# A change to a kernel

A Trainium2 kernel in raw Bass. Each change is traced through the code before it is run; then its result is given, and at the end why.

## The inputs

From the reference program:

~~~python
kernel_name = 'mk_gnn_ffn_d1_gnn_r8_ab80e1'
~~~

The reference program's inputs, by name, type and shape:

~~~text
x: float32 [12500, 256]
src: int32 [212500]
dst: int32 [212500]
edge_weight: float32 [212500]
L0_gnn_W: float32 [256, 256]
L0_gnn_b: float32 [256]
L0_ffn_Wr: float32 [256, 8]
L0_ffn_br: float32 [8]
L0_ffn_W1: float32 [8, 256, 256]
L0_ffn_b1: float32 [8, 256]
L0_ffn_g1: float32 [8, 256]
L0_ffn_be1: float32 [8, 256]
L0_ffn_m1: float32 [8, 256]
L0_ffn_v1: float32 [8, 256]
L0_ffn_W2: float32 [8, 256, 256]
L0_ffn_b2: float32 [8, 256]
L0_ffn_g2: float32 [8, 256]
L0_ffn_be2: float32 [8, 256]
L0_ffn_m2: float32 [8, 256]
L0_ffn_v2: float32 [8, 256]
L0_ffn_Wo: float32 [8, 256, 256]
L0_ffn_bo: float32 [8, 256]
~~~

## The kernel

This version passes the check below. Parts that the changes do not touch are left out, as marked.

~~~python
from contextlib import ExitStack
import concourse.bass as bass
from concourse import mybir
F32 = mybir.dt.float32
F32R = mybir.dt.float32r
I32 = mybir.dt.int32
ALU = mybir.AluOpType
ACT = mybir.ActivationFunctionType
AX_X = mybir.AxisListType.X
P = 128
D = 256
KT = D // P
E = 8
N = 12500
NE = 212500
NT = 125
TILES = N // NT
GT = 4
GN = GT * NT
G = TILES // GT
C = 18
WIN = C * P
PC = 3
PT = C // PC
PG = PT * GT
PS = PG // E
GR = 6
SR = 3
AHEAD = 2
LEAD = PG + PG // 2
ROWS = 125
COLS = NE // ROWS
SE = 125
SELF = -(-(N - NT + WIN) // P)
XN = 5
XC = N // NT // XN
XB = 8
LN_EPS = 1e-5
BN_EPS = 1e-3
NPAR = 5
def gnn_experts(nc, x, src, dst, edge_weight, W, b, Wr, br, W1, b1, g1, be1, m1, v1,
                W2, b2, g2, be2, m2, v2, Wo, bo, out):
    xn_table = nc.dram_tensor("xn_table", [N, D], F32).ap()
    sum_table = nc.dram_tensor("sum_table", [N + P, D], F32).ap()
    self_src = nc.dram_tensor("self_src", [NE], I32).ap()
    self_dst = nc.dram_tensor("self_dst", [NE], I32).ap()
    self_w = nc.dram_tensor("self_w", [NE], F32).ap()
    with ExitStack() as ctx:
        def sb(name, shape, dt=F32):
            return ctx.enter_context(nc.sbuf_tensor(name, shape, dt))
        def sem(name):
            return ctx.enter_context(nc.semaphore(name))
        with ExitStack() as early:
            xbuf = early.enter_context(nc.sbuf_tensor("xbuf", [P, XB, XN * D], F32))
            dstrows = early.enter_context(nc.sbuf_tensor("dstrows", [P, COLS], I32))
            below = early.enter_context(nc.sbuf_tensor("below", [P, COLS], F32))
            dst_all = early.enter_context(nc.sbuf_tensor("dst_all", [ROWS, COLS], I32))
            next_i = early.enter_context(nc.sbuf_tensor("next_i", [ROWS, 1], I32))
            start_row = early.enter_context(nc.sbuf_tensor("start_row", [1, 2, TILES + 1], F32))
            self_i = early.enter_context(nc.sbuf_tensor("self_i", [P, 2, SELF], I32))
            self_f = early.enter_context(nc.sbuf_tensor("self_f", [P, SELF], F32))
            part_i = early.enter_context(nc.sbuf_tensor("part_i", [P, 1], I32))
            edge_i = early.enter_context(nc.sbuf_tensor("edge_i", [SE, 3], I32))
            edge_w = early.enter_context(nc.sbuf_tensor("edge_w", [SE, 1], F32))
            dst_row = early.enter_context(nc.sbuf_tensor("dst_row", [SE, SE], I32))
            same = early.enter_context(nc.sbuf_tensor("same", [SE, 4, SE], F32))
            edge_f = early.enter_context(nc.sbuf_tensor("edge_f", [SE, 8], F32))
            node_i = early.enter_context(nc.sbuf_tensor("node_i", [P, NT], I32))
            thr_i = early.enter_context(nc.sbuf_tensor("thr_i", [P, TILES], I32))
            thrp_i = early.enter_context(nc.sbuf_tensor("thrp_i", [P, 1], I32))
            row_hit = early.enter_context(nc.sbuf_tensor("row_hit", [P, TILES], F32))
            bn_row = [early.enter_context(nc.sbuf_tensor(f"bn_row{n}", [NPAR * E * KT, P], F32)) for n in (1, 2)]
            bn_col = [early.enter_context(nc.sbuf_tensor(f"bn_col{n}", [P, NPAR * E * KT], F32)) for n in (1, 2)]
# ... lines 74 to 103 left out
        with ExitStack() as early:
            hot = early.enter_context(nc.sbuf_tensor("hot", [P, SR, PC, NT], F32))
# ... lines 106 to 122 left out
        with ExitStack() as early:
            b_row = early.enter_context(nc.sbuf_tensor("b_row", [1, D], F32))
            b_half = early.enter_context(nc.sbuf_tensor("b_half", [1, 2, D], F32R))
            bo_sb = early.enter_context(nc.sbuf_tensor("bo_sb", [E, D], F32))
            bo_half = early.enter_context(nc.sbuf_tensor("bo_half", [E, 2, D], F32R))
# ... lines 128 to 132 left out
        def ps(name):
            return ctx.enter_context(nc.psum_tensor(name, [P, 512], F32))
# ... lines 135 to 138 left out
        ps_mix = ps("ps_mix")
# ... lines 140 to 175 left out
        s_aggn = sem("agg_copied")
# ... lines 177 to 192 left out
        s_bo = sem("bo_product_done")
        s_boy = sem("bo_added")
        s_l1 = sem("layer1_done")
        s_h1 = sem("h1_hi_done")
# ... lines 197 to 201 left out
        s_y = sem("y_added")
        s_out = sem("y_stored")
        BODY_STEPS = 16
# ... lines 205 to 219 left out
        FULL, NO_SECOND, LAST = (True, True, True), (True, False, True), (False, False, False)
        def has_pieces(parts, s):
            return parts[0] if s < E // 2 else parts[1]
        def gathered_count(g, r):
            return 16 * PC * (PG // GR) * g + 16 * PC * (r // GR + 1)
        def split_count(g, s, u):
            return PS * (E * g + s) + u + 1
# ... lines 227 to 232 left out
            def load_x(c):
                if c >= XB:
                    sp.wait_ge(s_xout[c % XB], 16 * (c // XB))
                sp.dma_start(xbuf[0:NT, c % XB, :], x_v[:, c * XN * D:(c + 1) * XN * D]).then_inc(s_xin[c % XB], 16)
# ... lines 237 to 252 left out
            def load_lists(start, i, lists):
                for to, of in zip((idx, win_dst, win_w), lists):
                    sp.dma_start(to[:, i, :], of[bass.ds(start, WIN)].rearrange("(p c) -> p c", c=C)
                                 ).then_inc(s_win[i], 16)
            def start_of(tile):
                return sp.value_load(starts[0:1, bass.ds(tile, 1)], min_val=0, max_val=NE - WIN)
# ... lines 259 to 279 left out
                def load_edges(first):
                    edges = bass.ds(first, SE)
                    for to, of in ((edge_i[:, 0:1], src), (edge_i[:, 1:2], dst), (edge_w[:], edge_weight)):
                        sp.dma_start(to, of[edges].rearrange("(p o) -> p o", o=1)).then_inc(s_gin, 16)
                    sp.dma_start(dst_row[:], dst[edges].unsqueeze(0).broadcast_to([SE, SE])).then_inc(s_gin, 16)
# ... lines 285 to 295 left out
            def load_window(tile, i):
                start = start_of(tile)
                with sp.If(general_sp > 0):
                    load_lists(start, i, (self_src, self_dst, self_w))
                with sp.Else():
                    load_lists(start, i, (src, dst, edge_weight))
# ... lines 302 to 314 left out
            def load_x1(g):
                sp.dma_start(x1[:], x_t[bass.ds(g, 1)].rearrange("o p t d -> (o p) t d")).then_inc(s_x1in, 16)
# ... lines 317 to 320 left out
            def store_y(g):
                sp.wait_ge(s_y, GT * E * g + GT * E)
                sp.dma_start(out_t[bass.ds(g, 1)].rearrange("o p t d -> (o p) t d"), y).then_inc(s_out, 16)
            def body(g, parts, first=False):
                for s in range(0, E, 2):
                    if s == 2 and not first:
                        store_y(g - 1)
                    if parts == FULL:
                        tile = 2 + AHEAD + s // 2
                        sp.wait_ge(s_piece, PT * GT * g + PT * (tile + 1))
                        load_window(GT * g + GT + tile, tile % GT)
                    if parts[2] and s == 2:
                        sp.wait_ge(s_y, GT * E * g + GT)
                        load_x1(g + 1)
# ... lines 335 to 412 left out
            def deviations(n, half, wanted):
                act.wait_ge(s_var, wanted)
                nc.scalar.activation(small[0:NT, half, 3, 0:n], small[0:NT, half, 2, 0:n], ACT.Sqrt,
                                     bias=eps[0:NT, 0:1]).then_inc(s_dev, 1)
# ... lines 417 to 437 left out
            def weights_hi(n):
                act.wait_ge(s_wraw[n % 2], 16 * (n // 2 + 1))
                if n == 0:
                    nc.scalar.copy(gw_hi[:].rearrange("p k d -> p (k d)"), nat[:, 0, 0:KT * D]).then_inc(s_whi, 1)
                    return
                layer, pair = divmod(n - 1, 4)
                nc.scalar.copy(w_hi[layer][:, 2 * pair:2 * pair + 2].rearrange("p e k d -> p (e k d)"),
                               nat[:, n % 2, :]).then_inc(s_whi, 1)
            def copy_agg(tile, i):
                act.wait_ge(s_piece, PT * tile + PT)
                nc.scalar.copy(agg[:, i, :], ps_agg[0:NT, i % 2 * D:(i % 2 + 1) * D]).then_inc(s_aggn, 1)
            def rows_hi_of(q, r, gathered):
                i, u = r // PT % GT, r % PT
                act.wait_ge(s_gath[r % GR], gathered)
                act.wait_ge(s_piece, q - SR + 1)
                for c in range(PC):
                    k = u * PC + c
                    last = nc.scalar.activation(rows_hi[:, r % SR, c, :], gath[:, r % GR, c, :], ACT.Copy,
                                                scale=win_w[:, i, k:k + 1])
                last.then_inc(s_rhi, 1)
            def slot_rows_hi(g, s, us=range(PS)):
                for u in us:
                    r = LEAD + PS * s + u
                    rows_hi_of(PG * g + r, r, gathered_count(g, r))
            def split_hi(g, done, hi, out_sem, k):
                act.wait_ge(done, KT * g + k + 1)
                nc.scalar.copy(hi[:, k, :], ps_mix[:, 0:GN]).then_inc(out_sem, 1)
# ... lines 465 to 498 left out
                def copy_done(s):
                    if has_pieces(parts, s) and s % 2 == 1:
                        i = (s // 2 + 2) % GT
                        if i == 0:
                            act.wait_ge(s_ta, KT * g + 2 * KT)
                        copy_agg(GT * g + GT + 2 + s // 2, i)
# ... lines 505 to 510 left out
                    def rows(n):
                        for of, u in now[:n]:
                            slot_rows_hi(g, of, [u])
                        del now[:n]
# ... lines 515 to 546 left out
        def _(dve):
            steps = [0]
            def setup(ins):
                ins.then_inc(s_setup, 1)
                steps[0] += 1
                dve.wait_ge(s_setup, steps[0])
# ... lines 553 to 564 left out
            def layer_norm_stats(n, half, src_of, link):
                for m in range(n):
                    last = v.bn_stats(stat[0:NT, m, :], src_of(m))
                link(last)
                st = stat[0:NT, 0:n, :]
                sm = [small[0:NT, half, q, 0:n] for q in range(4)]
                v.tensor_tensor(sm[0], st[:, :, 1], st[:, :, 4], ALU.add)
                v.tensor_tensor(sm[1], st[:, :, 1], st[:, :, 4], ALU.subtract)
                link(v.tensor_tensor(sm[2], st[:, :, 2], st[:, :, 5], ALU.add))
                link(v.scalar_tensor_tensor(sm[3], sm[1], 0.25, sm[1], ALU.mult, ALU.mult))
                return v.scalar_tensor_tensor(sm[2], sm[2], 1.0 / D, sm[3], ALU.mult, ALU.add)
            def layer_norm_affine(n, half, j, link):
                sm = [small[0:NT, half, q, 0:n] for q in range(4)]
                link(v.reciprocal(affine[0:NT, 0, j:j + n], sm[3]))
                return v.scalar_tensor_tensor(affine[0:NT, 1, j:j + n], sm[0], -0.5, affine[0:NT, 0, j:j + n],
                                              ALU.mult, ALU.mult)
# ... lines 581 to 643 left out
                dve.wait_ge(s_starts, 1)
                v.tensor_copy(starts[:], thr_i[0:1, :]).then_inc(s_gstarts, 1)
                v.tensor_copy(edge_f[:, 0:1], part_i[0:SE, :]).then_inc(s_gstep, 1)
                dve.wait_ge(s_gstep, 1)
                v.tensor_scalar(same[:, 0, :], node_f[0:SE, 0:SE], edge_f[:, 0:1], None, ALU.is_lt)
                v.tensor_scalar(edge_f[:, 1:2], edge_f[:, 0:1], float(N), None, ALU.add).then_inc(s_gstep, 1)
                dve.wait_ge(s_gstep, 2)
                with dve.Fori(0, NE // SE) as c:
                    done = [0]
                    def glink(ins):
                        ins.then_inc(s_gloop, 1)
                        done[0] += 1
                        dve.wait_ge(s_gloop, c * 6 + done[0])
                    dve.wait_ge(s_gin, c * 64 + 64)
                    glink(v.tensor_copy(edge_f[:, 2:3], edge_i[:, 1:2]))
                    glink(v.tensor_scalar(same[:, 1, :], dst_row[:], edge_f[:, 2:3], None, ALU.is_equal))
                    v.tensor_scalar(same[:, 2, :], dst_row[:], edge_f[:, 2:3], edge_w[:], ALU.is_equal, ALU.mult)
                    glink(v.tensor_tensor(same[:, 3, :], same[:, 1, :], same[:, 0, :], ALU.mult))
                    glink(v.tensor_reduce(edge_f[:, 3:4], same[:, 3, :], AX_X, ALU.max))
                    glink(v.tensor_tensor(edge_f[:, 4:5], edge_f[:, 1:2], edge_f[:, 2:3], ALU.subtract))
                    glink(v.tensor_tensor(edge_f[:, 5:6], edge_f[:, 4:5], edge_f[:, 3:4], ALU.mult))
                    v.tensor_tensor(edge_i[:, 2:3], edge_f[:, 5:6], edge_f[:, 2:3], ALU.add).then_inc(s_gsame, 1)
                    dve.wait_ge(s_gmm, c + 1)
                    v.tensor_copy(gath[0:SE, 1, 0, :], ps_mix[0:SE, 0:D]).then_inc(s_gsum, 1)
                    assert done[0] == 6
            def stage(g, tile, i):
                dve.wait_ge(s_win[i], 48 * g + 48)
                return v.tensor_scalar(rel[:, i, :], win_dst[:, i, :], thr_f[:, bass.ds(tile, 1)], None, ALU.subtract)
            def onehot_weighted(q, r):
                i, u = r // PT % GT, r % PT
                dve.wait_ge(s_piece, q - SR + 1) if not (isinstance(q, int) and q < SR) else None
                for c in range(PC):
                    k = u * PC + c
                    last = v.tensor_scalar(hot[:, r % SR, c, :], node_f[:], rel[:, i, k:k + 1],
                                           win_w[:, i, k:k + 1], ALU.is_equal, ALU.mult)
                last.then_inc(s_hot, 1)
            def onehot_of_split(q, r):
                i, u = r // PT % GT, r % PT
                dve.wait_ge(s_piece, q - SR + 1)
                v.tensor_tensor(hot_r[:, r % SR, :, :], node_f[:].unsqueeze(1).broadcast_to([P, PC, NT]),
                                rel[:, i, u * PC:(u + 1) * PC].unsqueeze(2).broadcast_to([P, PC, NT]),
                                ALU.is_equal).then_inc(s_hot, 1)
            def rows_lo_of(r, c, split):
                i, k = r // PT % GT, r % PT * PC + c
                if c == 0:
                    dve.wait_ge(s_rhi, split)
                last = v.scalar_tensor_tensor(rows_lo[:, r % SR, c, :], gath[:, r % GR, c, :],
                                              win_w[:, i, k:k + 1], rows_hi[:, r % SR, c, :].bitcast(F32),
                                              ALU.mult, ALU.subtract)
                if c == PC - 1:
                    last.then_inc(s_rlo, 1)
            def slot_steps(g, s):
                steps = [(onehot_of_split, (PG * g + LEAD + PS * s + u, LEAD + PS * s + u)) for u in range(PS)]
                return steps + [(rows_lo_of, (LEAD + PS * s + u, c, split_count(g, s, u)))
                                for u in range(PS) for c in range(PC)]
            def run(steps, count):
                for step, args in steps[:count]:
                    step(*args)
                del steps[:count]
            def lo_half(lo, whole, hi, lo_done):
                v.tensor_tensor(lo, whole, hi.bitcast(F32), ALU.subtract).then_inc(lo_done, 1)
            def add_x1(g, i):
                dve.wait_ge(s_wp, 2 * g + i + 1)
                v.tensor_tensor(x1[:, 2 * i:2 * i + 2, :], ps_mix[0:NT, :].rearrange("p (t d) -> p t d", t=2),
                                x1[:, 2 * i:2 * i + 2, :], ALU.add).then_inc(s_x1, 1)
            def norm(g):
                if not (isinstance(g, int) and g == 0):
                    dve.wait_ge(s_t2, KT * g)
                for i in range(GT):
                    last = v.tensor_scalar(xn2[:, i, :], x1[:, i, :], affine[0:NT, 0, i:i + 1],
                                           affine[0:NT, 1, i:i + 1], ALU.mult, ALU.add)
                last.then_inc(s_xn2, 1)
            weights_left = list(range(13))
            def split_weights():
                n = weights_left.pop(0)
                dve.wait_ge(s_whi, n + 1)
                if n == 0:
                    lo_half(gw_lo[:].rearrange("p k d -> p (k d)"), nat[:, 0, 0:KT * D],
                            gw_hi[:].rearrange("p k d -> p (k d)"), s_wlo)
                    return
                layer, pair = divmod(n - 1, 4)
                lo_half(w_lo[layer][:, 2 * pair:2 * pair + 2].rearrange("p e k d -> p (e k d)"), nat[:, n % 2, :],
                        w_hi[layer][:, 2 * pair:2 * pair + 2].rearrange("p e k d -> p (e k d)"), s_wlo)
            def pieces(tiles):
                for tile in tiles:
                    setup(stage(tile // GT, tile, tile % GT))
                    for u in range(PT):
                        onehot_weighted(tile * PT + u, tile * PT + u)
                        if weights_left and u < 3:
                            split_weights()
            pieces(range(GT))
            for k in range(KT):
                dve.wait_ge(s_tahi, k + 1)
                lo_half(agg_lo[:, k, :], ps_mix[:, 0:GN], agg_hi[:, k, :], s_talo)
            pieces(range(GT, GT + 1))
            dve.wait_ge(s_x1in, 16)
            for i in range(2):
                add_x1(0, i)
            dve.wait_ge(s_x1, 2)
            layer_norm_stats(GT, 0, lambda m: x1[:, m, :], setup).then_inc(s_var, 1)
            dve.wait_ge(s_dev, XC + 1)
            setup(layer_norm_affine(GT, 0, 0, setup))
            norm(0)
            pieces(range(GT + 1, GT + 2))
            setup(stage(1, GT + 2, 2))
            for k in range(KT):
                dve.wait_ge(s_x2hi, k + 1)
                lo_half(x2_lo[:, k, :], ps_mix[:, 0:GN], x2_hi[:, k, :], s_x2lo)
            run(slot_steps(0, 0), PS + PS * PC)
            def add_y(g, e, half, first=False):
                if e == 0 and half == 0 and not first:
                    dve.wait_ge(s_out, 16 * g)
                dve.wait_ge(s_l3, GT * (E * g + e) + 2 * half + 2)
                for i in range(2 * half, 2 * half + 2):
                    into = x1[:, i, :] if e == 0 else y[:, i, :]
                    v.scalar_tensor_tensor(y[:, i, :], ps_y[half][0:NT, i % 2 * D:(i % 2 + 1) * D],
                                           probs[:, i, e:e + 1], into, ALU.mult, ALU.add).then_inc(s_y, 1)
            def body(g, parts, base, first=False):
                done = [0]
                def link(ins):
                    ins.then_inc(s_step, 1)
                    done[0] += 1
                    dve.wait_ge(s_step, base + done[0])
                def link_after(ins, other_steps, count):
                    ins.then_inc(s_step, 1)
                    done[0] += 1
                    run(other_steps, count)
                    dve.wait_ge(s_step, base + done[0])
                def hidden_lo(s, layer, k):
                    hi, lo, hi_done, lo_done = ((h1_hi, h1_lo, s_h1, s_h1lo), (h2_hi, h2_lo, s_h2, s_h2lo))[layer]
                    dve.wait_ge(hi_done, KT * (E * g + s) + k + 1)
                    lo_half(lo[:, k, :], h_full[:, k, :], hi[:, k, :], lo_done)
                def softmax_shift():
                    dve.wait_ge(s_lg, g + 1)
                    if not first:
                        dve.wait_ge(s_y, GT * E * g)
                    halves = ps_mix[0:NT, 0:GT * 2 * E].rearrange("p (t h e) -> p t h e", h=2, e=E)
                    bias = br_all[:].unsqueeze(1).broadcast_to([NT, GT, E])
                    link(v.tensor_tensor(probs[:], halves[:, :, 0, :], bias, ALU.add))
                    link(v.tensor_tensor(probs[:], halves[:, :, 1, :], probs[:], ALU.add))
                    link(v.tensor_reduce(psmall[:, 0, :], probs[:], AX_X, ALU.max))
                    v.tensor_tensor(probs[:], probs[:], psmall[:, 0, :].unsqueeze(2).broadcast_to([NT, GT, E]),
                                    ALU.subtract).then_inc(s_lgs, 1)
                def softmax_sums(steps):
                    dve.wait_ge(s_exp, g + 1)
                    link_after(v.tensor_reduce(psmall[:, 1, :], probs[:], AX_X, ALU.add), steps, 1)
                    link_after(v.reciprocal(psmall[:, 1, :], psmall[:, 1, :]), steps, 1)
                def softmax_scale():
                    link(v.tensor_tensor(probs[:], probs[:], psmall[:, 1, :].unsqueeze(2).broadcast_to([NT, GT, E]),
                                         ALU.mult))
                    link(v.tensor_copy(probs_hi[:], probs[:]))
                    v.tensor_copy(probs_three[:, :, 0, :], probs_hi[:].bitcast(F32))
                    v.tensor_copy(probs_three[:, :, 2, :], probs_hi[:].bitcast(F32))
                    v.tensor_tensor(probs_three[:, :, 1, :], probs[:], probs_hi[:].bitcast(F32),
                                    ALU.subtract).then_inc(s_prob, 1)
                def add_bo(i):
                    dve.wait_ge(s_bo, 2 * g + i + 1)
                    dve.wait_ge(s_y, GT * E * g + (i + 1) * GT)
                    v.tensor_tensor(y[:, 2 * i:2 * i + 2, :], ps_mix[0:NT, :].rearrange("p (t d) -> p t d", t=2),
                                    y[:, 2 * i:2 * i + 2, :], ALU.add).then_inc(s_boy, 1)
                def sum_steps(s):
                    if not (parts == FULL if s == E else has_pieces(parts, s)):
                        return []
                    if s % 2 == 0:
                        tile = 2 + s // 2
                        link(stage(g + 1 + tile // GT, GT * g + GT + tile, tile % GT))
                    return slot_steps(g, s)
                def lo_of_agg(k):
                    dve.wait_ge(s_tahi, KT * g + KT + k + 1)
                    lo_half(agg_lo[:, k, :], ps_mix[:, 0:GN], agg_hi[:, k, :], s_talo)
                def lo_of_x2(k):
                    dve.wait_ge(s_x2hi, KT * g + KT + k + 1)
                    lo_half(x2_lo[:, k, :], ps_mix[:, 0:GN], x2_hi[:, k, :], s_x2lo)
                steps = []
                for s in range(E):
                    steps += sum_steps(s + 1) if s < E - 1 else []
                    hidden_lo(s, 0, 0)
                    if 0 < s < E - 1:
                        run(steps, 1)
                    hidden_lo(s, 0, 1)
                    if s == 0:
                        if not first:
                            for half in range(2):
                                add_y(g - 1, E - 1, half)
                        run(steps, PS)
                        softmax_shift()
                    if parts[2] and s == 6:
                        dve.wait_ge(s_dev, g + XC + 2)
                        link_after(layer_norm_affine(GT, 0, 0, lambda ins: link_after(ins, steps, 1)), steps, 1)
                        norm(g + 1)
                    if parts[2] and s == 7:
                        lo_of_x2(0)
                    if s == 2:
                        add_bo(0)
                        dve.wait_ge(s_boy, 2 * g + 1)
                    if 0 < s < E - 1:
                        run(steps, max(len(steps) - PS * PC, 0))
                    if parts[2] and s == 4:
                        lo_of_agg(0)
                    run(steps, 0 if s == E - 2 else 2 * PC if s == E - 1 else PC)
                    if parts[2] and s == 5:
                        dve.wait_ge(s_x1in, 16 * g + 32)
                        add_x1(g + 1, 0)
                    if s > 0:
                        add_y(g, s - 1, 0, first)
                    if s < E - 2:
                        run(steps, PC)
                    if s == E - 2:
                        hidden_lo(s, 1, 0)
                    if s > 0:
                        add_y(g, s - 1, 1)
                    if s == 2:
                        add_bo(1)
                        dve.wait_ge(s_boy, 2 * g + 2)
                    if parts[2] and s == 4:
                        lo_of_agg(1)
                    if parts[2] and s == 5:
                        add_x1(g + 1, 1)
                    if parts[2] and s == 7:
                        lo_of_x2(1)
                    if s == E - 1:
                        steps = sum_steps(E)
                        run(steps, PS)
                    if s == 0:
                        softmax_sums(steps)
                    if s == 1:
                        run(steps, 1)
                    if s != E - 2:
                        hidden_lo(s, 1, 0)
                        run(steps, PC if s == 2 else 2)
                    hidden_lo(s, 1, 1)
                    run(steps, PC if s == E - 2 else PS * PC)
                    if s == 0:
                        softmax_scale()
                    if parts[2] and s == 5:
                        dve.wait_ge(s_x1, 2 * g + 4)
                        layer_norm_stats(GT, 0, lambda m: x1[:, m, :], link).then_inc(s_var, 1)
                if parts == FULL:
                    assert done[0] == BODY_STEPS, done
                return done[0]
            body(0, FULL, 0, first=True)
            with dve.Fori(1, G - 2) as g:
                body(g, FULL, g * BODY_STEPS)
            n = body(G - 2, NO_SECOND, (G - 2) * BODY_STEPS)
            body(G - 1, LAST, (G - 2) * BODY_STEPS + n)
            for half in range(2):
                add_y(G - 1, E - 1, half)
        @block.tensor
        def _(pe):
            mm = nc.tensor.matmul
            pe.wait_ge(s_hit, 1)
            mm(ps_mix[0:TILES, 0:1], row_hit[0:ROWS, :], ones[0:ROWS, 0:1], start=True, stop=True).then_inc(s_rows, 1)
            pe.wait_ge(s_start, 1)
            mm(ps_mix[0:1, 0:TILES], find[0:TILES, 5:6], ident[0:TILES, 0:TILES], start=True, stop=True)
            mm(ps_mix[0:1, P:P + TILES], find[0:TILES, 4:5], ident[0:TILES, 0:TILES], start=True, stop=True)
            mm(ps_mix[0:1, 2 * P:2 * P + 1], find[0:ROWS, 8:9], ones[0:ROWS, 0:1],
               start=True, stop=True).then_inc(s_start_t, 1)
            n_small = 2 * NPAR + 4
            pe.wait_ge(s_small, 16 * n_small)
            pe.wait_ge(s_starts, 1)
            rows = NPAR * E * KT
            for n in range(2):
                last = mm(ps_mix[:, n * D:n * D + rows], bn_row[n][:], ident[0:rows, 0:rows], start=True, stop=True)
            last.then_inc(s_bnt, 1)
            pe.wait_ge(s_bn, 1)
            pe.wait_ge(s_flag, 1)
            general_pe = pe.value_load(general[0:1, 0:1], min_val=0, max_val=1)
            with pe.If(general_pe > 0):
                with pe.Fori(0, NE // SE) as c:
                    pe.wait_ge(s_grow, c * 16 + 16)
                    pe.wait_ge(s_gsame, c + 1)
                    mm(ps_mix[0:SE, 0:D], same[:, 2, :], gath[0:SE, 0, 0, :], start=True, stop=True).then_inc(s_gmm, 1)
            def product(out, hi_l, lo_l, hi_r, lo_r, start=True, stop=True):
                mm(out, hi_l, hi_r, start=start, stop=False)
                mm(out, hi_l, lo_r, start=False, stop=False)
                return mm(out, lo_l, hi_r, start=False, stop=stop)
            def sum_piece(q, r, gathered, split=None):
                tile, u = r // PT, r % PT
                o = ps_agg[0:NT, tile % 2 * D:(tile % 2 + 1) * D]
                pe.wait_ge(s_hot, q + 1)
                if split is None:
                    pe.wait_ge(s_gath[r % GR], gathered)
                    for c in range(PC):
                        last = mm(o, hot[:, r % SR, c, :], gath[:, r % GR, c, :],
                                  start=(u == 0 and c == 0), stop=(u == PT - 1 and c == PC - 1))
                else:
                    pe.wait_ge(s_rhi, split)
                    for c in range(PC):
                        mm(o, hot_r[:, r % SR, c, :], rows_hi[:, r % SR, c, :],
                           start=(u == 0 and c == 0), stop=False)
                    pe.wait_ge(s_rlo, split)
                    for c in range(PC):
                        last = mm(o, hot_r[:, r % SR, c, :], rows_lo[:, r % SR, c, :],
                                  start=False, stop=(u == PT - 1 and c == PC - 1))
                last.then_inc(s_piece, 1)
            def transpose_block(src_of, k, done):
                for i in range(GT):
                    last = nc.tensor.transpose(ps_mix[:, i * NT:(i + 1) * NT], src_of[:, i, k * P:(k + 1) * P],
                                               ident[0:NT, 0:NT])
                last.then_inc(done, 1)
            def w_product(i):
                for t in range(2):
                    tile = slice((2 * i + t) * NT, (2 * i + t + 1) * NT)
                    o = ps_mix[0:NT, t * D:(t + 1) * D]
                    mm(o, ones_r[:], b_pair[:], start=True, stop=False)
                    for k in range(KT):
                        last = product(o, agg_hi[:, k, tile], agg_lo[:, k, tile], gw_hi[:, k, :], gw_lo[:, k, :],
                                       start=False, stop=k == KT - 1)
                last.then_inc(s_wp, 1)
            for r in range(PG):
                if r >= PT and r % PT == 0:
                    pe.wait_ge(s_aggn, r // PT)
                sum_piece(r, r, gathered_count(0, r))
            pe.wait_ge(s_aggn, GT)
            transpose_block(agg, 0, s_ta)
            pe.wait_ge(s_talo, 1)
            transpose_block(agg, 1, s_ta)
            for r in range(PG, PG + PT):
                sum_piece(r, r, gathered_count(0, r))
            pe.wait_ge(s_talo, 2)
            pe.wait_ge(s_wlo, 1)
            pe.wait_ge(s_stacked, 16 * 5)
            w_product(0)
            pe.wait_ge(s_x1, 1)
            w_product(1)
            pe.wait_ge(s_aggn, GT + 1)
            for r in range(PG + PT, LEAD):
                sum_piece(r, r, gathered_count(0, r))
            pe.wait_ge(s_xn2, 1)
            transpose_block(xn2, 0, s_t2)
            pe.wait_ge(s_x2lo, 1)
            transpose_block(xn2, 1, s_t2)
            pe.wait_ge(s_wlo, 13)
            def output(g, e, first=False):
                for i in range(GT):
                    if i % 2 == 0 and not (first and e == 0):
                        pe.wait_ge(s_y, GT * (E * g + e) + i - 2)
                    o = ps_y[i // 2][0:NT, i % 2 * D:(i % 2 + 1) * D]
                    tile = slice(i * NT, (i + 1) * NT)
                    for k in range(KT):
                        if i == 0:
                            pe.wait_ge(s_h2, KT * (E * g + e) + k + 1)
                        mm(o, h2_hi[:, k, tile], w_hi[2][:, e, k, :], start=k == 0, stop=False)
                        mm(o, h2_hi[:, k, tile], w_lo[2][:, e, k, :], start=False, stop=False)
                        if i == 0:
                            pe.wait_ge(s_h2lo, KT * (E * g + e) + k + 1)
                        last = mm(o, h2_lo[:, k, tile], w_hi[2][:, e, k, :], start=False, stop=k == KT - 1)
                    last.then_inc(s_l3, 1)
            def body(g, parts, first=False):
                def layer(s, n):
                    ps_o, hi, lo, done = ((ps_h1, x2_hi, x2_lo, s_l1), (ps_h2, h1_hi, h1_lo, s_l2))[n]
                    if n == 0 and s == 0:
                        pe.wait_ge(s_x2lo, KT * g + KT)
                    if n == 1:
                        pe.wait_ge(s_h1lo, KT * (E * g + s) + KT)
                    if n == 0 and not (first and s == 0):
                        pe.wait_ge(s_h1, KT * (E * g + s))
                    if n == 1 and not (first and s == 0):
                        pe.wait_ge(s_h2, KT * (E * g + s))
                    for m in range(KT):
                        for k in range(KT):
                            cols = slice(m * P, (m + 1) * P)
                            last = product(ps_o[m][:, 0:GN], w_hi[n][:, s, k, cols], w_lo[n][:, s, k, cols],
                                           hi[:, k, :], lo[:, k, :], start=k == 0, stop=k == KT - 1)
                        last.then_inc(done, 1)
                def sums(s):
                    if has_pieces(parts, s):
                        if s % 2 == 0:
                            pe.wait_ge(s_aggn, GT * g + GT + s // 2 + 2)
                        for u in range(PS):
                            r = LEAD + PS * s + u
                            sum_piece(PG * g + r, r, gathered_count(g, r), split_count(g, s, u))
                def logits():
                    for i in range(GT):
                        o = ps_mix[0:NT, i * 2 * E:(i + 1) * 2 * E]
                        tile = slice(i * NT, (i + 1) * NT)
                        for k in range(KT):
                            pair = wr_pair[:, k, :, :].rearrange("p h e -> p (h e)")
                            mm(o, x2_hi[:, k, tile], pair, start=k == 0, stop=False)
                            last = mm(o, x2_lo[:, k, tile], pair, start=False, stop=k == KT - 1)
                    last.then_inc(s_lg, 1)
                def bo_product(i):
                    for t in range(2):
                        last = mm(ps_mix[0:NT, t * D:(t + 1) * D], probs_t[:, 2 * i + t, :], bo_three[:],
                                  start=True, stop=True)
                    last.then_inc(s_bo, 1)
                for s in range(E):
                    layer(s, 0)
                    if s == 0 and not first:
                        output(g - 1, E - 1)
                    if s < E - 1:
                        sums(s)
                    if s == 0:
                        logits()
                    if s == 2:
                        pe.wait_ge(s_pts, g + 1)
                        bo_product(0)
                    if parts[2] and s == 4:
                        pe.wait_ge(s_aggn, GT * g + 2 * GT)
                        transpose_block(agg, 0, s_ta)
                    if parts[2] and s == 5:
                        pe.wait_ge(s_talo, KT * g + 2 * KT)
                        w_product(0)
                    if parts[2] and s == 7:
                        pe.wait_ge(s_xn2, g + 2)
                        transpose_block(xn2, 0, s_t2)
                    if s > 0:
                        output(g, s - 1, first)
                    if s == 1:
                        pe.wait_ge(s_prob, g + 1)
                        for i in range(GT):
                            last = nc.tensor.transpose(ps_mix[0:3 * E, i * NT:(i + 1) * NT],
                                                       probs_three[:, i, :, :].rearrange("p h e -> p (h e)"),
                                                       ident[0:NT, 0:NT])
                        last.then_inc(s_pt, 1)
                    if s == 2:
                        pe.wait_ge(s_boy, 2 * g + 1)
                        bo_product(1)
                    if parts[2] and s == 4:
                        pe.wait_ge(s_talo, KT * g + KT + 1)
                        transpose_block(agg, 1, s_ta)
                    if parts[2] and s == 5:
                        pe.wait_ge(s_x1, 2 * g + 3)
                        w_product(1)
                    if parts[2] and s == 7:
                        pe.wait_ge(s_x2lo, KT * g + KT + 1)
                        transpose_block(xn2, 1, s_t2)
                    if s == E - 1:
                        sums(s)
                    layer(s, 1)
            body(0, FULL, first=True)
            with pe.Fori(1, G - 2) as g:
                body(g, FULL)
            body(G - 2, NO_SECOND)
            body(G - 1, LAST)
            output(G - 1, E - 1)
_INS = ["x", "src", "dst", "edge_weight", "L0_gnn_W", "L0_gnn_b", "L0_ffn_Wr", "L0_ffn_br", "L0_ffn_W1", "L0_ffn_b1",
        "L0_ffn_g1", "L0_ffn_be1", "L0_ffn_m1", "L0_ffn_v1", "L0_ffn_W2", "L0_ffn_b2", "L0_ffn_g2", "L0_ffn_be2",
        "L0_ffn_m2", "L0_ffn_v2", "L0_ffn_Wo", "L0_ffn_bo"]
def kernel(**inputs):
    import numpy as _np
    import concourse.bacc as _bacc
    from concourse import mybir as _mybir
    from concourse.bass_utils import run_bass_kernel_spmd as _run
    nc = _bacc.Bacc("TRN2", target_bir_lowering=False, num_devices=1)
    arrays, args = {}, []
    for name in _INS:
        a = _np.ascontiguousarray(inputs[name])
        arrays[f"in_{name}"] = a
        args.append(nc.dram_tensor(f"in_{name}", a.shape, _mybir.dt.from_np(a.dtype), kind="ExternalInput").ap())
    args.append(nc.dram_tensor("out_x", (N, D), F32, kind="ExternalOutput").ap())
    gnn_experts(nc, *args)
    r = _run(nc, [arrays], core_ids=[0])
    return r.results[0]["out_x"]
~~~

## The check

Each version is built for the chip and then run in the instruction-level simulator with its race detector on. The run must end, and the outputs must be finite and agree with the reference within bounds. A version can fail by a data race, a semaphore race, a deadlock, NaN or inf, wrong values, a read of memory that it has not written, or a refusal by the build. The simulator fills memory that was never written with NaN and refuses most reads of bytes that still belong to an earlier tile. The race detector takes semaphore waits and drains, with what follows from them, as order. Queue order serves between TensorE's matmuls and transposes, except in the row-tile case below; on another engine it does not order a compute instruction's write after an earlier compute instruction's read, whatever the distance. It also counts as data races, when nothing orders them, two engines on one PSUM bank and 32-partition quadrant, reads included; two matmuls from different row tiles of one tiling mode into one bank and quadrant; and two Pool instructions in which different Q7 cores both read or both write the same 16 partitions, the cores being counted from each operand's start partition. A wait on an engine's compute instruction covers its earlier compute instructions. Most reads of SBUF or PSUM bytes last written under another tensor's name are refused, padding included.

## Change 1, to the kernel above

~~~diff
--- before.py
+++ after.py
@@ -841,6 +841,9 @@
                     if parts[2] and s == 4:
                         lo_of_agg(0)
                     run(steps, 0 if s == E - 2 else 2 * PC if s == E - 1 else PC)
+                    if s == 3:
+                        add_bo(1)
+                        dve.wait_ge(s_boy, 2 * g + 2)
                     if parts[2] and s == 5:
                         dve.wait_ge(s_x1in, 16 * g + 32)
                         add_x1(g + 1, 0)
@@ -852,9 +855,6 @@
                         hidden_lo(s, 1, 0)
                     if s > 0:
                         add_y(g, s - 1, 1)
-                    if s == 2:
-                        add_bo(1)
-                        dve.wait_ge(s_boy, 2 * g + 2)
                     if parts[2] and s == 4:
                         lo_of_agg(1)
                     if parts[2] and s == 5:
~~~

### Trace

1. The diff has two hunks, both in the Vector `body`.
 - Hunk 1 adds, at `s == 3` after `run(steps, ... PC)` and before `add_y(g, 2, 0)`, the calls `add_bo(1)` and `dve.wait_ge(s_boy, 2 * g + 2)`.
 - Hunk 2 removes the same pair from `s == 2`, after `add_y(g, 1, 1)`.
 - Touched: bank `ps_mix` (read), `y[:, 2:4, :]` (read and written), and semaphores `s_bo`, `s_y`, `s_boy`. No name, shape or size changes.

2. Can the moved waits be met? `add_bo(1)` waits `s_bo >= 2g+2` and `s_y >= 32g+8`. TensorE gives the second `s_bo` at its `s == 2`, after `s_boy >= 2g+1`, which `add_bo(0)` supplies at Vector `s == 2`. `s_y` reaches 32g+8 with `add_y(g, 1, 1)`, earlier on Vector. TensorE never waits for `s_boy` 2g+2. No cycle appears.

3. Is `y` still in order? For g=0, `add_y(0, 1, 1)` brings `s_y` to 8, and `add_bo(1)` waits for 8 before reading `y[:, 2:4]`. `add_y(g, 2, 0)` touches `y[:, 0:2]`. `add_y(g, 2, 1)` reads `y[:, 2:4]` after `dve.wait_ge(s_boy, 2 * g + 2)`. Addition still lands once per group, before the later experts and the store. Closed by that wait. The increments of `s_boy` stay in order 2g+1, 2g+2, each waited for.

4. Who writes `ps_mix` after `bo_product(1)`? TensorE at `s == 3` runs `layer(3,0)`, `sums(3)`, `output(g,2)`, `layer(3,1)`, none into `ps_mix`. At `s == 4` with `parts[2]` comes `pe.wait_ge(s_aggn, GT * g + 2 * GT)` and `transpose_block(agg, 0, s_ta)`, which overwrites columns 0 to 499 of all 128 partitions. What orders that write after the read in `add_bo(1)`?

5. In the old place, `add_bo(1)` stood before `hidden_lo(2, 1, 0)`. `output(g, 2)` waits for `s_h2lo` of expert 2 at TensorE `s == 3`, so the read was covered. In the new place `hidden_lo(2, 1, *)` and `hidden_lo(3, 0, *)` both precede the read, so `s_h2lo` of expert 2 and `s_h1lo` of expert 3 no longer cover it.

6. FULL bodies, g=0 and a middle g=10. PT=6, PG=24, PS=3. At Vector `s == 3` the slot-4 list has 12 steps: 1 runs, then 2, then PC=3 `rows_lo_of` steps, finishing piece u=0. Then `add_bo(1)`. The 6 remaining steps follow, giving `s_rlo` for u=1 and u=2. TensorE's `sums(4)` waits `s_rlo >= split_count(g, 4, 2)` = 3(8g+4)+3, which is 15 for g=0 and 255 for g=10, before the transpose. A wait on those instructions covers the earlier `add_bo(1)`. Closed for FULL.

7. Body G-2 = 23 uses `NO_SECOND = (True, False, True)`. `has_pieces(parts, 4)` is `parts[1]`, False, so `sum_steps(4)` returns `[]` and TensorE's `sums(4)` does nothing. `parts[2]` is True, so the transpose remains. Step 6's cover is gone.

8. Last TensorE waits before that transpose, g=23:
 - `output(23, 2)`: `s_y` up to 32g+8 (= `add_y(g,1,1)`) and `s_h2lo` of expert 2; both precede `add_bo(1)`.
 - `layer(3, 1)`: `s_h1lo` of expert 3 (before `add_bo(1)`), `s_h2` of expert 2.
 - `layer(4, 0)`: `s_h1` through expert 3, a ScalarE count. Its chain needs `h_full` free, hence at most the lo half of expert 2.
 - `s_aggn >= 4g+8` = 100: the copy of tile 99, made by `copy_done(3)` after `s_piece` = 600. Those pieces are slot 3, whose Vector steps ran in the `s == 2` iteration.

9. Could ScalarE carry the order indirectly? Its body is partly left out. `copy_done(3)` belongs to expert 3. The first Vector signals after `add_bo(1)` are `s_y` of expert 2 and `s_h2lo` of expert 3, which a ScalarE step for expert 4's first layer would need. No printed line makes tile 99's copy follow either.

10. So in group 23 the Vector read of `ps_mix[0:NT, :]` and the TensorE transpose into that bank are unordered. The Trainium skill's PSUM page says two engines on one bank and quadrant at once collide, and that the hardware does not arbitrate. If the transpose wins, `y` also takes wrong values.

11. LAST (g=24) has `parts[2]` False, so no later `ps_mix` write in the body exists. Closed.

12. Forecast: no deadlock and no `y` fault. The certain weakness is the missing order in body G-2 between `add_bo(1)` and `transpose_block(agg, 0, s_ta)`, which the race detector should meet as a data race. The residual doubt is the unprinted ScalarE order.

Verdict before the run: it fails with a data race (chance of passing: 10 in 100).

### Result

The version failed with a data race.

~~~text
PsumBankConflict: PSUM bank conflict (core 0): PE WRITE(ps_mix) and the earlier DVE READ(ps_mix) both use PSUM bank 7, partitions 0-31, and nothing orders them: the earlier instruction is DVE instruction #5070 and engine PE is only synchronized with DVE instructions through #5069.
Prior Instruction I-4952 : DVE TensorTensor wait:S[y_added]>=744 out=[dt.float32@nat_set+512:[[4096, 125], [1, 512]]] in=[dt.float32@ps_mix_set:[[512, 125], [1, 512]], dt.float32@nat_set+512:[[4096, 125], [1, 512]]] op=AluOpType.add  update:S[bo_added]++1
Current Instruction I-7589 :  PE Matmult wait:S[agg_copied]>=100 out=[dt.float32@ps_mix_set:[[512, 128], [1, 125]]] in=[dt.float32@ident_set:[[128, 125], [1, 125]], dt.float32@nat_set+3072:[[4096, 125], [1, 128]]] start_tensor_calc=True stop_tensor_calc=True is_transpose=True tile_size=(128, 128) tile_position=(0, 0) 
~~~

## Trying a fix

Steps 7, 8 and 10 found this fault: `y_added` 744 = 32·23+8 and `agg_copied` 100 = 4·23+8 place it in group 23. The Vector read is #5070; TensorE is ordered only through #5069. TensorE must wait for `s_boy` 2g+2 before `transpose_block(agg, 0, s_ta)`.

~~~diff
--- before.py
+++ after.py
@@ -1041,4 +1041,5 @@
                     if parts[2] and s == 4:
                         pe.wait_ge(s_aggn, GT * g + 2 * GT)
+                        pe.wait_ge(s_boy, 2 * g + 2)
                         transpose_block(agg, 0, s_ta)
                     if parts[2] and s == 5:
~~~

The second `s_boy` increment sits on the last read of `ps_mix` in `add_bo(1)`, so the wait orders the transpose in every body that has one. Vector reaches it at `s == 3` with TensorE work already issued, so no cycle appears. The next `s_boy` increment follows Vector's own wait for 2g+2, so the count is safe. The body G-1 has no transpose. Left-out ScalarE lines remain a small doubt. Chance of passing: 94 in 100.

The patched version passed the check.

The run confirms that the wait closes the race; the patched version was not run on a chip. It cures the fault and keeps the move. It holds group 23's transpose behind the add, which the shared bank requires; in FULL bodies `s_rlo` already gave that order. "TensorE must wait" is too strong: `add_bo(1)` before `hidden_lo(3, 0, 1)` is another place. "The body G-1 has no transpose" is false: `probs_three` is transposed at `s == 1`.

## Why change 1 failed

The rule is the check's, and also that of the Trainium skill's PSUM page: two engines on one bank and quadrant need an order, reads included. Before the change the add stood ahead of `hidden_lo(2, 1, *)`, whose `s_h2lo` count, 374 in group 23, `output(23, 2)` waits for. A chip is exposed too: a transpose arriving first would feed wrong sums into `y`. Whether its timing brings the two together was not run.

The trace in hindsight. The forecast was right, by the right cause. Step 7 decided it; steps 5 and 6 supplied the old and the FULL covers, and their counts 15 and 255 recount correctly.

Step 8 is false in "Those pieces are slot 3". Tile 99 has pieces 594 to 599, r = 42 to 47, which are slots 2 and 3. Slot 2's Vector steps ran at `s == 1`, slot 3's at `s == 2`. Both precede the moved add, so the finding stands.

The ScalarE parts of steps 8 and 9 ("Its chain needs `h_full` free") rested on left-out lines. The failing run settles the doubt, since the detector found no order through any engine. The patched version passed with one direct wait on the add.

To carry over. When a PSUM access is moved later past instructions whose semaphores the bank's next user on another engine waits for, recheck the order in every specialised body, above all those where skipped work removes a wait that covered the access by chance.
